# A change to a kernel

A Trainium2 kernel in raw Bass for eight cores. Each change is traced through the code before it is run; then its result is given, and at the end why.

## The inputs

From the reference program:

~~~python
kernel_name = 'mk_seq_preln_d1_jaxref_2048_2ab35a'
def setup_inputs(seed: int = 0):
    np.random.seed(seed)
    _w = jnp.asarray
    def _L0_attn_setup():
        import jax, jax.numpy as jnp
        import numpy as np
        D_MODEL = 2048
        N_QUERY = 4
        N_HEAD = 8
        D_HEAD = D_MODEL // (N_QUERY * N_HEAD)
        D_KV = D_HEAD * N_HEAD
        BATCH, SEQ = (2, 2048)
        key = jax.random.key(seed)
        ks = jax.random.split(key, 5)
        w_scale = 1.0 / np.sqrt(D_MODEL).astype(np.float32)
        x = jax.random.normal(ks[0], (BATCH, SEQ, D_MODEL), jnp.float32)
        Wq = jax.random.normal(ks[1], (D_MODEL, D_MODEL), jnp.float32) * w_scale
        Wk = jax.random.normal(ks[2], (D_KV, D_MODEL), jnp.float32) * w_scale
        Wv = jax.random.normal(ks[3], (D_KV, D_MODEL), jnp.float32) * w_scale
        memory = jax.random.normal(ks[4], (D_KV, D_KV), jnp.float32) * 0.02
        memory_norm = jnp.ones((D_KV, 1), jnp.float32)
        memory_weight = jnp.ones((1,), jnp.float32)
        return dict(x=x, Wq=Wq, Wk=Wk, Wv=Wv, memory=memory, memory_norm=memory_norm, memory_weight=memory_weight)
    _L0_attn_in = _L0_attn_setup()
    def _L0_ffn_setup():
        import jax, jax.numpy as jnp
        import numpy as np
        HIDDEN = 2048
        INTER = 8192
        B, S = (4, 1024)
        def _qmatmul(x, w_int8, scale):
            y = jnp.einsum('bsh,ho->bso', x, w_int8.astype(x.dtype))
            return y * scale
        key = jax.random.key(seed)
        ks = jax.random.split(key, 7)
        x = jax.random.normal(ks[0], (B, S, HIDDEN), dtype=jnp.float32)
        w_gate = jax.random.randint(ks[1], (HIDDEN, INTER), -128, 128, dtype=jnp.int32).astype(jnp.int8)
        w_up = jax.random.randint(ks[2], (HIDDEN, INTER), -128, 128, dtype=jnp.int32).astype(jnp.int8)
        w_down = jax.random.randint(ks[3], (INTER, HIDDEN), -128, 128, dtype=jnp.int32).astype(jnp.int8)
        s_gate = jax.random.uniform(ks[4], (INTER,), dtype=jnp.float32) * 0.02 + 0.001
        s_up = jax.random.uniform(ks[5], (INTER,), dtype=jnp.float32) * 0.02 + 0.001
        s_down = jax.random.uniform(ks[6], (HIDDEN,), dtype=jnp.float32) * 0.02 + 0.001
        return {'x': x, 'w_gate': w_gate, 'w_up': w_up, 'w_down': w_down, 's_gate': s_gate, 's_up': s_up, 's_down': s_down}
    _L0_ffn_in = _L0_ffn_setup()
    _d = {
        "L0_attn_x": _L0_attn_in["x"],
        "L0_attn_Wq": _L0_attn_in["Wq"],
        "L0_attn_Wk": _L0_attn_in["Wk"],
        "L0_attn_Wv": _L0_attn_in["Wv"],
        "L0_attn_memory": _L0_attn_in["memory"],
        "L0_attn_memory_norm": _L0_attn_in["memory_norm"],
        "L0_attn_memory_weight": _L0_attn_in["memory_weight"],
        "L0_ffn_w_gate": _L0_ffn_in["w_gate"],
        "L0_ffn_w_up": _L0_ffn_in["w_up"],
        "L0_ffn_w_down": _L0_ffn_in["w_down"],
        "L0_ffn_s_gate": _L0_ffn_in["s_gate"],
        "L0_ffn_s_up": _L0_ffn_in["s_up"],
        "L0_ffn_s_down": _L0_ffn_in["s_down"],
    }
    _x0 = _d["L0_attn_x"]
    _d["L0_attn_x"] = jax.random.normal(jax.random.fold_in(jax.random.key(seed), 1), (4, 2048, 2048), dtype=_x0.dtype)
    del _x0
    return _d
~~~

## The kernel

This version passes the check below.

~~~python
import contextlib
import numpy as np
import ml_dtypes
import concourse.bass as bass
import concourse.mybir as mybir
from concourse.bass_utils import run_bass_kernel_spmd
F32 = mybir.dt.float32
BF16 = mybir.dt.bfloat16
I8 = mybir.dt.int8
I32 = mybir.dt.int32
AF = mybir.ActivationFunctionType
ALU = mybir.AluOpType
AX = mybir.AxisListType
BF = ml_dtypes.bfloat16
D = 2048
INTER = 8192
EPS = 1e-5
RD = 1.0 / 2048.0
HALF_EXP = 0x1FBD1DF5
BOUND = -1.05 / 8.0
SEM_NAMES = (
    "const", "wv", "wk", "memw", "xs0", "xs1", "xs2", "x1a", "x1b", "out",
    "ring0", "ring1", "ring2", "ring3",
    "bn", "sqrt", "apply", "tr", "trev", "kv", "kvfree", "ksq", "qsq", "vinit", "wcol", "csu",
    "fdone", "ffree", "bias", "sc", "ex", "av", "avfree", "num", "rcp", "pt", "padd", "stat",
    "emin", "eexp", "sigma", "tm", "var2", "sqrt2", "ln2", "th", "fuse", "y", "dve", "pool", "accz",
)
MEM_AT = {6: (0, 0), 9: (0, 1), 12: (0, 2), 15: (0, 3), 22: (1, 0), 25: (1, 1), 28: (1, 2), 31: (1, 3)}
ELU_AT = {p - 1: m for p, m in MEM_AT.items()}
STAT_AT = {7: (0, 0), 10: (0, 1), 13: (0, 2), 16: (0, 3), 23: (1, 0), 26: (1, 1), 29: (1, 2)}
LS_AT = 17
LN2_AT = (18, 19, 20)
V_LS = 24
V_LN = 28
def group_size(key):
    return {"q": 16, "g": 16, "u": 16, "d": 16, "md": 4, "mf": 4}.get(key[0], 1)
def pair_groups(P):
    b, i2 = divmod(P, 16)
    j = i2 + 2
    m = MEM_AT.get(P)
    md = [("md",) + m] if m else []
    mf = [("mf",) + m + (fc,) for fc in range(4)] if m else []
    if b == 0 and j < 16:
        return ([("qn", j - 1, 1)] + md + [("q", j, 0)] + mf[0:2] + [("q", j, 1)] + mf[2:4] + [("qn", j, 0)])
    if P == 14:
        return [("qn", 15, 1)]
    if P == LS_AT:
        return [("ls", 0, 0), ("ls", 0, 1)]
    return md + mf
def ffn_groups(b):
    out = []
    for qt in range(4):
        for it in range(16):
            out += [("g", b, qt, it), ("u", b, qt, it)]
        out += [("d", b, qt, dch) for dch in range(16)]
    return out
PRO_KN = [("kn", m) for m in range(10)]
POST = [("q", 0, 0), ("kn", 10), ("q", 0, 1), ("kn", 11), ("kn", 12), ("qn", 0, 0), ("q", 1, 0), ("kn", 13),
        ("kn", 14), ("kn", 15), ("q", 1, 1), ("qn", 0, 1), ("qn", 1, 0)]
PAIRS = [pair_groups(P) for P in range(32)]
FFN = [ffn_groups(0), ffn_groups(1)]
FFN_ORDER = FFN[0][:V_LS] + [("ls", 1, 0), ("ls", 1, 1)] + FFN[0][V_LS:] + FFN[1]
ORDER = PRO_KN + POST + [g for p in PAIRS for g in p] + FFN_ORDER
GI = {g: i for i, g in enumerate(ORDER)}
FV = {g: v for v, g in enumerate(FFN[0] + FFN[1])}
QI = {(j, b): 2 * j + b for j in range(16) for b in range(2)}
MI = {m: i for i, m in enumerate(MEM_AT.values())}
def steps_of(groups):
    parts = [(g, c) for g in groups for c in range(group_size(g))]
    n = len(parts)
    return [parts[k * n // 16:(k + 1) * n // 16] for k in range(16)]
FILL = [steps_of(p) for p in PAIRS]
DONE = [[g for g, c in FILL[P][k] if c == group_size(g) - 1] for P in range(32) for k in range(16)]
def av_step(kt):
    return {11: 14, 12: 15, 13: 15, 14: 16, 15: 17}.get(kt, kt + 4)
AV_AT = {}
for _P in range(32):
    for _kt in range(16):
        AV_AT.setdefault(16 * _P + av_step(_kt), []).append((_P, _kt))
KV = []
for _i in range(16):
    KV.append(("v", _i))
    if _i % 4 == 3:
        KV += [("k", _i // 4, kc) for kc in range(4)]
KVI = {g: i for i, g in enumerate(KV)}
def unit_of(key):
    return key[1] if key[0] == "q" else 16 + FV[key]
def slot_of(unit):
    return (unit + 2) % 4
def freed_by(unit):
    return ("q", unit, 1) if unit < 16 else (FFN[0] + FFN[1])[unit - 16]
def build_nc():
    nc = bass.Bass("TRN2", target_bir_lowering=False)
    x_d = nc.dram_tensor("x", [2048, D], F32, kind="ExternalInput").ap()
    xt_d = nc.dram_tensor("xt", [16, 128, 1024], F32, kind="ExternalInput").ap()
    wqt_d = nc.dram_tensor("wqt", [16, 128, 2048], F32, kind="ExternalInput").ap()
    wkt_d = nc.dram_tensor("wkt", [4, 128, 2048], F32, kind="ExternalInput").ap()
    wvt_d = nc.dram_tensor("wvt", [128, 8192], F32, kind="ExternalInput").ap()
    mem_d = nc.dram_tensor("memi", [128, 2048], F32, kind="ExternalInput").ap()
    mnorm_d = nc.dram_tensor("mnorm", [128, 512], F32, kind="ExternalInput").ap()
    mw_d = nc.dram_tensor("mw", [128, 1], F32, kind="ExternalInput").ap()
    wf_d = nc.dram_tensor("wf8", [192, 128, 2048], I8, kind="ExternalInput").ap()
    sg_d = nc.dram_tensor("sg", [128, 64], F32, kind="ExternalInput").ap()
    su_d = nc.dram_tensor("su", [128, 64], F32, kind="ExternalInput").ap()
    sd_d = nc.dram_tensor("sd", [128, 16], F32, kind="ExternalInput").ap()
    eyeb_d = nc.dram_tensor("eyeb", [128, 128], BF16, kind="ExternalInput").ap()
    blk_d = nc.dram_tensor("blk", [128, 128], BF16, kind="ExternalInput").ap()
    ones_d = nc.dram_tensor("ones", [128, 128], F32, kind="ExternalInput").ap()
    yt_d = nc.dram_tensor("yt", [16, 128, 1024], F32, kind="ExternalOutput").ap()
    with contextlib.ExitStack() as es:
        def sbt(n, shp, dt):
            return es.enter_context(nc.sbuf_tensor(n, shp, dt))
        def pst(n):
            return es.enter_context(nc.psum_tensor(n, [128, 512], F32))
        eyeb = sbt("eyeb_s", [128, 128], BF16)
        blk = sbt("blk_s", [128, 128], BF16)
        ones = sbt("ones_s", [128, 128], F32)
        mem_s = sbt("mem_s", [128, 4, 512], BF16)
        mnorm = sbt("mnorm_s", [128, 4, 128], BF16)
        mw_s = sbt("mw_s", [128, 1], F32)
        wcol = sbt("wcol", [128, 2], F32)
        epsc = sbt("epsc", [128, 1], F32)
        sg_s = sbt("sg_s", [128, 64], F32)
        su_s = sbt("su_s", [128, 64], F32)
        sd_s = sbt("sd_s", [128, 16], F32)
        bias_s = sbt("bias_s", [128, 64], F32)
        kmq = sbt("kmq", [128, 16], F32)
        kmax = sbt("kmax", [128, 4], F32)
        qm = sbt("qm", [128, 1], F32)
        bnd = sbt("bnd", [128, 1], F32)
        bst = sbt("bst", [128, 2, 24], F32)
        stat = sbt("stat", [128, 2, 8], F32)
        k_fm = sbt("k_fm", [128, 4, 2048], BF16)
        v_tm = sbt("v_tm", [128, 16, 4, 192], BF16)
        q0 = sbt("q0", [128, 16, 512], BF16)
        q1 = sbt("q1", [128, 16, 512], BF16)
        x1a = sbt("x1a", [128, 16, 512], F32)
        x1b = sbt("x1b", [128, 16, 512], F32)
        fused = sbt("fused", [128, 16, 512], BF16)
        ring = sbt("ring", [128, 4, 2048], BF16)
        et = sbt("et", [128, 10, 512], BF16)
        sigma = sbt("sigma", [128, 4, 512], BF16)
        sqb = sbt("sqb", [128, 2, 512], BF16)
        num = sbt("num", [128, 512], BF16)
        den = sbt("den", [128, 512], F32)
        rm = sbt("rm", [128, 512], F32)
        tm = sbt("tm", [128, 2, 512], F32)
        pt = sbt("pt", [128, 512], F32)
        acc = sbt("acc", [128, 2, 512], F32)
        sbank = [pst("ps%d" % i) for i in range(4)]
        avb = [pst("pav0"), pst("pav1")]
        fbank = [pst("pf0"), pst("pf1")]
        tbank = [avb[h][:].bitcast(BF16) for h in range(2)]
        S = {k: es.enter_context(nc.semaphore("s_" + k)) for k in SEM_NAMES}
        qs = [q0, q1]
        x1s = [x1a, x1b]
        lnown = x1b[:].bitcast(BF16).rearrange("p a (h t) -> p (a h) t", h=2)
        lnoth = x1a[:].bitcast(BF16).rearrange("p a (h t) -> p (a h) t", h=2)
        lnq = [lnown[:, 0:16, :], lnown[:, 16:32, :], lnoth[:, 0:16, :], lnoth[:, 16:32, :]]
        wv = q1
        wk = fused[:].rearrange("p a t -> p (a t)").rearrange("p (j f) -> p j f", f=2048)
        ring_flat = ring[:].rearrange("p s f -> p (s f)").bitcast(F32)
        xstage = [ring_flat[:, 0:2048], ring_flat[:, 2048:4096],
                  q0[:].rearrange("p a t -> p (a t)").bitcast(F32)[:, 2048:4096]]
        ringw = [ring[:, s, :].rearrange("p (c m) -> p c m", m=128) for s in range(4)]
        lnst = [et[:, 4 * s:4 * s + 4, :].rearrange("p a t -> p (a t)") for s in range(2)]
        th = et[:, 8:10, :].rearrange("p a t -> p (a t)").bitcast(F32)
        ga = sqb[:, 0, :]
        sig32 = sigma[:].rearrange("p a t -> p (a t)").bitcast(F32)
        nmean = sig32[:, 0:512]
        rstd = sig32[:, 512:1024]
        v_ev = v_tm[:].rearrange("p i a (c d) -> p i a c d", d=64)
        def run_pe(t):
            def transposes(i):
                t.wait_ge(S["apply"], i + 1)
                for h in range(2):
                    if i > 0:
                        t.wait_ge(S["trev"], 2 * i - 1 + h)
                    for c in range(8):
                        cc = 8 * h + c
                        ins = t.transpose(tbank[h][:, c * 128:(c + 1) * 128],
                                          lnst[i % 2][:, cc * 128:(cc + 1) * 128], eyeb[:])
                    ins.then_inc(S["tr"], 1)
            def project_v(i):
                gi = KVI["v", i]
                if i == 0:
                    t.wait_ge(S["wv"], 16)
                t.wait_ge(S["trev"], 2 * i + 2)
                if gi >= 4:
                    t.wait_ge(S["kvfree"], gi - 3)
                for c in range(16):
                    ins = t.matmul(sbank[gi % 4][:], lnq[i // 4][:, c, (i % 4) * 128:(i % 4 + 1) * 128],
                                   wv[:, c, :], start=(c == 0), stop=(c == 15))
                ins.then_inc(S["kv"], 1)
            def project_k(qt, kc):
                gi = KVI["k", qt, kc]
                if qt == 0 and kc == 0:
                    t.wait_ge(S["wk"], 64)
                t.wait_ge(S["kvfree"], gi - 3)
                for c in range(16):
                    ins = t.matmul(sbank[gi % 4][:], wk[:, kc, c * 128:(c + 1) * 128], lnq[qt][:, c, :],
                                   start=(c == 0), stop=(c == 15))
                ins.then_inc(S["kv"], 1)
            def part(key, c):
                kind = key[0]
                gi = GI[key]
                bank = fbank[gi % 2][:]
                n = group_size(key)
                if c == 0 and gi >= 2:
                    t.wait_ge(S["ffree"], gi - 1)
                if kind in ("q", "g", "u", "d"):
                    unit = unit_of(key)
                    if c == 0:
                        t.wait_ge(S["ring%d" % slot_of(unit)], 16 * (unit // 4 + 1))
                    w = ringw[slot_of(unit)][:, c, :]
                    if kind == "q":
                        rhs = lnq[key[2]][:, c, :]
                    elif kind in ("g", "u"):
                        if c == 0 and key[2:] == (0, 0) and kind == "g":
                            t.wait_ge(S["ln2"], 16 * (key[1] + 1))
                        rhs = qs[key[1]][:, c, :]
                    else:
                        if key[3] == 0:
                            t.wait_ge(S["fuse"], 64 * key[1] + 16 * key[2] + c + 1)
                        rhs = fused[:, c, :]
                elif kind == "kn":
                    t.wait_ge(S["ksq"], key[1] + 1)
                    w, rhs = blk[:], sigma[:, key[1] % 4, :]
                elif kind == "qn":
                    t.wait_ge(S["qsq"], QI[key[1:]] + 1)
                    w, rhs = blk[:], sqb[:, key[2], :]
                elif kind == "md":
                    if c == 0:
                        t.wait_ge(S["sigma"], 4 * MI[key[1:3]] + 4)
                    w, rhs = mnorm[:, c, :], sigma[:, c, :]
                elif kind == "mf":
                    w, rhs = mem_s[:, c, key[3] * 128:(key[3] + 1) * 128], sigma[:, c, :]
                else:
                    t.wait_ge(S["stat"], 16 * (key[1] + 1))
                    w, rhs = ones[:], acc[:, key[2], :]
                ins = t.matmul(bank, w, rhs, start=(c == 0), stop=(c == n - 1))
                if c == n - 1:
                    ins.then_inc(S["fdone"], 1)
            def group(key):
                for c in range(group_size(key)):
                    part(key, c)
            def scores(P, k):
                n = 16 * P + k
                kc = P % 4
                q = qs[P // 16]
                if k == 0:
                    t.wait_ge(S["ffree"], GI["q", P % 16, P // 16] + 1)
                if n == 0:
                    t.wait_ge(S["kvfree"], 32)
                if n >= 2:
                    t.wait_ge(S["ex"], 2 * (n - 1))
                t.matmul(sbank[2 * (n % 2)][:], k_fm[0:64, kc, k * 128:(k + 1) * 128], q[0:64, P % 16, :],
                         start=True, stop=True, tile_position=(0, 0))
                t.matmul(sbank[2 * (n % 2) + 1][:], k_fm[64:128, kc, k * 128:(k + 1) * 128], q[64:128, P % 16, :],
                         start=True, stop=True, tile_position=(64, 0)).then_inc(S["sc"], 1)
            def attend(P, kt):
                n = 16 * P + kt
                for s in range(2):
                    t.wait_ge(S["ex"], 2 * n + s + 1)
                    if kt == 0 and P > 0:
                        t.wait_ge(S["avfree"], 2 * P - 1 + s)
                    t.matmul(avb[s][:], v_tm[:, kt, P % 4, 64 * s:64 * s + 128], et[:, (2 * n + s) % 10, :],
                             start=(kt == 0), stop=(kt == 15)).then_inc(S["av"], 1)
            t.wait_ge(S["const"], 16 * 7)
            t.wait_ge(S["memw"], 32)
            transposes(0)
            for i in range(16):
                if i < 15:
                    transposes(i + 1)
                project_v(i)
                if i >= 6:
                    group(("kn", i - 6))
                if i % 4 == 3:
                    for kc in range(4):
                        project_k(i // 4, kc)
            for key in POST:
                group(key)
            t.wait_ge(S["trev"], 32)
            t.wait_ge(S["vinit"], 1)
            for P in range(32):
                for k in range(16):
                    scores(P, k)
                    for key, c in FILL[P][k]:
                        part(key, c)
                    for Pa, kt in AV_AT.get(16 * P + k, ()):
                        attend(Pa, kt)
            for at, key in enumerate(FFN_ORDER):
                group(key)
                if at == 0:
                    attend(31, 14)
                    attend(31, 15)
        def run_dve(v):
            n_own = [0]
            def own(ins):
                n_own[0] += 1
                ins.then_inc(S["dve"], 1)
                return n_own[0]
            v.memset(epsc[:], EPS)
            v.memset(v_tm[:, :, :, 64:128], 1.0).then_inc(S["vinit"], 1)
            v.wait_ge(S["wcol"], 1)
            v.tensor_scalar(out=wcol[:, 1:2], in0=wcol[:, 0:1], scalar1=-1.0, scalar2=1.0,
                            op0=ALU.mult, op1=ALU.add).then_inc(S["csu"], 1)
            v.tensor_scalar(out=sg_s[:], in0=sg_s[:], scalar1=0.5, scalar2=None,
                            op0=ALU.mult).then_inc(S["csu"], 1)
            v.wait_ge(S["csu"], 2)
            v.tensor_tensor(su_s[:], su_s[:], sg_s[:], ALU.mult).then_inc(S["csu"], 1)
            def st(i, c):
                return stat[:, i % 2, c:c + 1]
            def moments(i):
                v.wait_ge(S["xs%d" % (i % 3)], 16 * (i // 3 + 1))
                for c in range(4):
                    ins = v.bn_stats(bst[:, i % 2, 6 * c:6 * c + 6], xstage[i % 3][:, c * 512:(c + 1) * 512])
                n = own(ins)
                v.wait_ge(S["dve"], n)
                v.bn_aggr(stat[:, i % 2, 0:2], bst[:, i % 2, :]).then_inc(S["bn"], 1)
            def normalize(i):
                v.wait_ge(S["sqrt"], i + 1)
                n = own(v.reciprocal(st(i, 3), st(i, 2)))
                v.wait_ge(S["dve"], n)
                n = own(v.scalar_tensor_tensor(out=st(i, 4), in0=st(i, 0), scalar=-1.0, in1=st(i, 3),
                                               op0=ALU.mult, op1=ALU.mult))
                if i >= 2:
                    v.wait_ge(S["tr"], 2 * i - 2)
                v.wait_ge(S["dve"], n)
                v.tensor_scalar(out=lnst[i % 2], in0=xstage[i % 3], scalar1=st(i, 3), scalar2=st(i, 4),
                                op0=ALU.mult, op1=ALU.add).then_inc(S["apply"], 1)
            def k_square(m):
                qt, kc = divmod(m, 4)
                if m >= 4:
                    v.wait_ge(S["fdone"], GI["kn", m - 4] + 1)
                v.wait_ge(S["kvfree"], KVI["k", qt, kc] + 1)
                kk = k_fm[:, kc, qt * 512:(qt + 1) * 512]
                v.tensor_tensor(sigma[:, kc, :], kk, kk, ALU.mult).then_inc(S["ksq"], 1)
            def bias_of(j, b, n):
                P = 16 * b + j
                v.wait_ge(S["ffree"], n)
                n = own(v.tensor_tensor(bnd[:], qm[:], kmax[:, j % 4:j % 4 + 1], ALU.mult))
                v.wait_ge(S["dve"], n)
                n = own(v.tensor_scalar(out=bnd[:].bitcast(I32), in0=bnd[:].bitcast(I32), scalar1=1, scalar2=None,
                                        op0=ALU.logical_shift_right))
                v.wait_ge(S["dve"], n)
                n = own(v.tensor_scalar(out=bnd[:].bitcast(I32), in0=bnd[:].bitcast(I32), scalar1=HALF_EXP,
                                        scalar2=None, op0=ALU.add))
                v.wait_ge(S["dve"], n)
                for s in range(2):
                    for to in range(2):
                        ins = v.tensor_scalar(out=bias_s[64 * to:64 * to + 64, 2 * P + s:2 * P + s + 1],
                                              in0=bnd[64 * s:64 * s + 64, :], scalar1=BOUND, scalar2=None,
                                              op0=ALU.mult)
                ins.then_inc(S["bias"], 1)
            def evacuate(key):
                kind = key[0]
                gi = GI[key]
                bank = fbank[gi % 2][:]
                v.wait_ge(S["fdone"], gi + 1)
                if kind == "kn":
                    m = key[1]
                    v.reduce_max(kmq[:, (m % 4) * 4 + m // 4:(m % 4) * 4 + m // 4 + 1], bank,
                                 axis=AX.X).then_inc(S["ffree"], 1)
                    if m >= 12:
                        v.wait_ge(S["ffree"], gi + 1)
                        own(v.reduce_max(kmax[:, m - 12:m - 11], kmq[:, (m - 12) * 4:(m - 12) * 4 + 4], axis=AX.X))
                elif kind == "q":
                    j, b = key[1:]
                    if j == 0 and b == 1:
                        v.wait_ge(S["kv"], 32)
                    v.tensor_copy(qs[b][:, j, :], bank).then_inc(S["ffree"], 1)
                    if j > 0:
                        v.wait_ge(S["fdone"], GI["qn", j - 1, b] + 1)
                    v.wait_ge(S["ffree"], gi + 1)
                    v.tensor_tensor(sqb[:, b, :], qs[b][:, j, :], qs[b][:, j, :], ALU.mult).then_inc(S["qsq"], 1)
                elif kind == "qn":
                    j, b = key[1:]
                    v.wait_ge(S["dve"], n_own[0])
                    v.reduce_max(qm[:], bank, axis=AX.X).then_inc(S["ffree"], 1)
                    bias_of(j, b, gi + 1)
                elif kind == "md":
                    for c in range(4):
                        ins = v.reciprocal(rm[:, c * 128:(c + 1) * 128], bank[:, c * 128:(c + 1) * 128])
                    ins.then_inc(S["ffree"], 1)
                    v.wait_ge(S["ffree"], gi + 1)
                elif kind == "mf":
                    at = 4 * MI[key[1:3]] + key[3]
                    if at >= 2:
                        v.wait_ge(S["padd"], at - 1)
                    v.scalar_tensor_tensor(out=tm[:, at % 2, :], in0=bank, scalar=wcol[:, 0:1], in1=rm[:],
                                           op0=ALU.mult, op1=ALU.mult).then_inc(S["ffree"], 1)
                elif kind == "ls":
                    if key[2] == 0:
                        v.tensor_scalar(out=nmean, in0=bank, scalar1=-RD, scalar2=None,
                                        op0=ALU.mult).then_inc(S["ffree"], 1)
                    else:
                        v.tensor_scalar(out=rstd, in0=bank, scalar1=RD, scalar2=EPS,
                                        op0=ALU.mult, op1=ALU.add).then_inc(S["ffree"], 1)
                        v.wait_ge(S["ffree"], gi + 1)
                        n = own(v.tensor_tensor(rm[:], nmean, nmean, ALU.mult))
                        v.wait_ge(S["dve"], n)
                        v.tensor_tensor(rstd, rstd, rm[:], ALU.subtract).then_inc(S["var2"], 1)
                elif kind == "g":
                    v.wait_ge(S["th"], 64 * key[1] + 16 * key[2] + key[3] + 1)
                    v.scalar_tensor_tensor(out=ga, in0=th, scalar=1.0, in1=bank, op0=ALU.add,
                                           op1=ALU.mult).then_inc(S["ffree"], 1)
                elif kind == "u":
                    b, qt, it = key[1:]
                    v.wait_ge(S["ffree"], gi)
                    v.scalar_tensor_tensor(out=fused[:, it, :], in0=bank,
                                           scalar=su_s[:, 16 * qt + it:16 * qt + it + 1], in1=ga,
                                           op0=ALU.mult, op1=ALU.mult).then_inc(S["fuse"], 1)
                    v.wait_ge(S["fuse"], 64 * b + 16 * qt + it + 1)
                    v.engine_nop().then_inc(S["ffree"], 1)
                else:
                    b, qt, dch = key[1:]
                    v.scalar_tensor_tensor(out=x1s[b][:, dch, :], in0=bank, scalar=sd_s[:, dch:dch + 1],
                                           in1=x1s[b][:, dch, :], op0=ALU.mult, op1=ALU.add
                                           ).then_inc(S["ffree"], 1)
            def av_out(P):
                if P > 0:
                    v.wait_ge(S["pt"], P)
                v.wait_ge(S["av"], 32 * P + 31)
                v.tensor_scalar(out=num[0:64, :], in0=avb[0][0:64, :], scalar1=wcol[0:64, 1:2], scalar2=None,
                                op0=ALU.mult).then_inc(S["num"], 1)
                v.tensor_copy(den[0:64, :], avb[0][64:128, :]).then_inc(S["avfree"], 1)
                v.wait_ge(S["av"], 32 * P + 32)
                v.tensor_scalar(out=num[64:128, :], in0=avb[1][64:128, :], scalar1=wcol[64:128, 1:2], scalar2=None,
                                op0=ALU.mult).then_inc(S["num"], 1)
                v.tensor_copy(den[64:128, :], avb[1][0:64, :]).then_inc(S["avfree"], 1)
            def den_part(P, c):
                if c == 0:
                    v.wait_ge(S["avfree"], 2 * P + 2)
                v.reciprocal(den[:, c * 128:(c + 1) * 128], den[:, c * 128:(c + 1) * 128]).then_inc(S["rcp"], 1)
            def elu_min(m, i4):
                b, qg = m
                if i4 == 0:
                    prev = MI[m] - 1
                    if prev >= 0:
                        v.wait_ge(S["fdone"], GI[("mf",) + list(MI)[prev] + (3,)] + 1)
                    else:
                        v.wait_ge(S["fdone"], GI["kn", 15] + 1)
                    if b == 1 and qg == 0:
                        v.wait_ge(S["ln2"], 16)
                v.tensor_scalar(out=sigma[:, i4, :], in0=qs[b][:, 4 * qg + i4, :], scalar1=0.0, scalar2=None,
                                op0=ALU.min).then_inc(S["emin"], 1)
            def elu_max(m, i4):
                b, qg = m
                v.wait_ge(S["eexp"], 4 * MI[m] + i4 + 1)
                v.scalar_tensor_tensor(out=sigma[:, i4, :], in0=sigma[:, i4, :], scalar=-1.0,
                                       in1=qs[b][:, 4 * qg + i4, :], op0=ALU.add, op1=ALU.max
                                       ).then_inc(S["sigma"], 1)
            def ln2_scale(b):
                v.wait_ge(S["sqrt2"], b + 1)
                for c in range(4):
                    n = own(v.reciprocal(rstd[:, c * 128:(c + 1) * 128], rstd[:, c * 128:(c + 1) * 128]))
                v.wait_ge(S["dve"], n)
                n = own(v.tensor_tensor(nmean, nmean, rstd, ALU.mult))
                v.wait_ge(S["dve"], n)
            def ln2_chunk(b, c):
                if c == 0:
                    v.wait_ge(S["padd"], 16 * (b + 1))
                n = own(v.tensor_tensor(tm[:, c % 2, :], x1s[b][:, c, :], rstd, ALU.mult))
                v.wait_ge(S["dve"], n)
                v.tensor_tensor(qs[b][:, c, :], tm[:, c % 2, :], nmean, ALU.add).then_inc(S["ln2"], 1)
            v.wait_ge(S["const"], 16 * 7)
            moments(0)
            for i in range(16):
                if i < 15:
                    moments(i + 1)
                normalize(i)
                if i >= 8:
                    evacuate(("kn", i - 8))
                if i >= 5:
                    k_square(i - 5)
            evacuate(("kn", 8))
            evacuate(("kn", 9))
            for m in range(11, 14):
                k_square(m)
            for key in POST:
                evacuate(key)
                if key in (("kn", 10), ("kn", 11)):
                    k_square(key[1] + 4)
            for P in range(32):
                elu = ELU_AT.get(P)
                for k in range(16):
                    for key in DONE[16 * P + k]:
                        evacuate(key)
                    if P > 0:
                        if k == 1:
                            av_out(P - 1)
                        if 4 <= k < 8:
                            den_part(P - 1, k - 4)
                    if elu and 8 <= k < 12:
                        elu_min(elu, k - 8)
                    if elu and 10 <= k < 14:
                        elu_max(elu, k - 10)
                    if P == LS_AT and k == 15:
                        ln2_scale(0)
                    if P in LN2_AT and k >= 10:
                        c = 6 * LN2_AT.index(P) + k - 10
                        if c < 16:
                            ln2_chunk(0, c)
            for at, key in enumerate(FFN_ORDER):
                evacuate(key)
                if at == 0:
                    av_out(31)
                if 1 <= at < 5:
                    den_part(31, at - 1)
                if at == V_LN:
                    ln2_scale(1)
                if V_LN < at <= V_LN + 16:
                    ln2_chunk(1, at - V_LN - 1)
        def run_act(a):
            a.wait_ge(S["const"], 16 * 7)
            a.activation(wcol[:, 0:1], mw_s[:], AF.Sigmoid).then_inc(S["wcol"], 1)
            def root(i):
                a.wait_ge(S["bn"], i + 1)
                a.activation(stat[:, i % 2, 2:3], stat[:, i % 2, 1:2], AF.Sqrt, bias=epsc[:]).then_inc(S["sqrt"], 1)
            def tile_out(i):
                for h in range(2):
                    a.wait_ge(S["tr"], 2 * i + h + 1)
                    a.activation(lnq[i // 4][:, 8 * h:8 * h + 8, (i % 4) * 128:(i % 4 + 1) * 128],
                                 tbank[h].rearrange("p (c t) -> p c t", t=128), AF.Copy).then_inc(S["trev"], 1)
            def kv_out(key):
                gi = KVI[key]
                a.wait_ge(S["kv"], gi + 1)
                if key[0] == "v":
                    a.activation(v_ev[:, key[1], :, 0:3:2, :],
                                 sbank[gi % 4][:].rearrange("p (a c d) -> p a c d", c=2, d=64),
                                 AF.Copy).then_inc(S["kvfree"], 1)
                else:
                    a.activation(k_fm[:, key[2], key[1] * 512:(key[1] + 1) * 512], sbank[gi % 4][:],
                                 AF.Copy).then_inc(S["kvfree"], 1)
            a.wait_ge(S["vinit"], 1)
            root(0)
            for i in range(16):
                if i < 15:
                    root(i + 1)
                tile_out(i)
                if i > 0:
                    kv_out(("v", i - 1))
                    if (i - 1) % 4 == 3:
                        for kc in range(4):
                            kv_out(("k", (i - 1) // 4, kc))
            kv_out(("v", 15))
            for kc in range(4):
                kv_out(("k", 3, kc))
            for P in range(32):
                b, j = divmod(P, 16)
                elu = ELU_AT.get(P)
                for k in range(16):
                    n = 16 * P + k
                    if k == 0:
                        a.wait_ge(S["bias"], QI[j, b] + 1)
                    a.wait_ge(S["sc"], n + 1)
                    for s in range(2):
                        if n >= 5:
                            a.wait_ge(S["av"], 2 * (n - 5) + s + 1)
                        a.activation(et[:, (2 * n + s) % 10, :], sbank[2 * (n % 2) + s][:], AF.Exp,
                                     bias=bias_s[:, 2 * P + s:2 * P + s + 1], scale=0.125).then_inc(S["ex"], 1)
                    if elu and 9 <= k < 13:
                        a.wait_ge(S["emin"], 4 * MI[elu] + k - 9 + 1)
                        a.activation(sigma[:, k - 9, :], sigma[:, k - 9, :], AF.Exp).then_inc(S["eexp"], 1)
                    if P == LS_AT and k == 15:
                        a.wait_ge(S["var2"], 1)
                        a.activation(rstd, rstd, AF.Sqrt).then_inc(S["sqrt2"], 1)
            a.wait_ge(S["csu"], 3)
            for key in FFN_ORDER:
                if key[0] == "g":
                    b, qt, it = key[1:]
                    a.wait_ge(S["fdone"], GI[key] + 1)
                    if GI[key] > GI["g", 0, 0, 0]:
                        a.wait_ge(S["ffree"], GI[key] - 1)
                    a.activation(th, fbank[GI[key] % 2][:], AF.Tanh,
                                 scale=sg_s[:, 16 * qt + it:16 * qt + it + 1]).then_inc(S["th"], 1)
                elif key == ("ls", 1, 1):
                    a.wait_ge(S["var2"], 2)
                    a.activation(rstd, rstd, AF.Sqrt).then_inc(S["sqrt2"], 1)
        def run_pool(g):
            n_own = [0]
            def own(ins):
                n_own[0] += 1
                ins.then_inc(S["pool"], 1)
                return n_own[0]
            def load(unit):
                s = slot_of(unit)
                if unit < 4:
                    g.wait_ge(S["apply"], 14 if s >= 2 else 16)
                else:
                    g.wait_ge(S["fdone"], GI[freed_by(unit - 4)] + 1)
                src = wqt_d[unit] if unit < 16 else wf_d[(unit - 16) % 192]
                g.dma_start(out=ring[:, s, :], in_=src, single_packet=True).then_inc(S["ring%d" % s], 16)
            def pair_sum(P):
                b, c = divmod(P, 16)
                if c == 0:
                    g.wait_ge(S["x1a" if b == 0 else "x1b"], 16)
                g.wait_ge(S["num"], 2 * P + 2)
                g.wait_ge(S["rcp"], 4 * P + 4)
                g.wait_ge(S["pool"], n_own[0])
                n_mem = sum(1 for p in MEM_AT if p <= P)
                n_mom = sum(1 for p in STAT_AT if p <= P)
                if n_mem:
                    g.wait_ge(S["padd"], 4 * n_mem)
                if n_mom:
                    g.wait_ge(S["stat"], 4 * n_mom)
                g.tensor_tensor(pt[:], num[:], den[:], ALU.mult).then_inc(S["pt"], 1)
                g.wait_ge(S["pt"], P + 1)
                own(g.tensor_tensor(x1s[b][:, c, :], x1s[b][:, c, :], pt[:], ALU.add))
            def mem_sum(m):
                b, qg = m
                for fc in range(4):
                    at = 4 * MI[m] + fc
                    g.wait_ge(S["ffree"], GI["mf", b, qg, fc] + 1)
                    g.wait_ge(S["pool"], n_own[0])
                    c = 4 * qg + fc
                    g.tensor_tensor(x1s[b][:, c, :], x1s[b][:, c, :], tm[:, at % 2, :],
                                    ALU.add).then_inc(S["padd"], 1)
            def moments(m):
                b, qg = m
                if m == (1, 0):
                    g.wait_ge(S["fdone"], GI["ls", 0, 1] + 1)
                    g.memset(acc[:], 0.0).then_inc(S["accz"], 1)
                g.wait_ge(S["accz"], b + 1)
                g.wait_ge(S["padd"], 4 * MI[m] + 4)
                for c in range(4 * qg, 4 * qg + 4):
                    g.wait_ge(S["pool"], n_own[0])
                    if c > 0:
                        g.wait_ge(S["stat"], 16 * b + c)
                    xc = x1s[b][:, c, :]
                    own(g.tensor_tensor(pt[:], xc, xc, ALU.mult))
                    own(g.tensor_tensor(acc[:, 0, :], acc[:, 0, :], xc, ALU.add))
                    g.wait_ge(S["pool"], n_own[0])
                    g.tensor_tensor(acc[:, 1, :], acc[:, 1, :], pt[:], ALU.add).then_inc(S["stat"], 1)
            g.dma_start(out=wv[:].rearrange("p c f -> p (c f)"), in_=wvt_d[:], single_packet=True
                        ).then_inc(S["wv"], 16)
            for kc in range(4):
                g.dma_start(out=wk[:, kc, :], in_=wkt_d[kc], single_packet=True).then_inc(S["wk"], 16)
            g.dma_start(out=mem_s[:].rearrange("p c f -> p (c f)"), in_=mem_d[:]).then_inc(S["memw"], 16)
            g.dma_start(out=mnorm[:].rearrange("p c f -> p (c f)"), in_=mnorm_d[:]).then_inc(S["memw"], 16)
            g.memset(acc[:], 0.0).then_inc(S["accz"], 1)
            for unit in range(4):
                load(unit)
            for P in range(32):
                if P < 16:
                    load(P + 4)
                if P > 0:
                    pair_sum(P - 1)
                if P in MEM_AT:
                    mem_sum(MEM_AT[P])
                if P in STAT_AT:
                    moments(STAT_AT[P])
            for unit in range(20, 400):
                load(unit)
                if unit == 21:
                    pair_sum(31)
                    moments((1, 3))
        def run_sync(y):
            for dst, src in ((eyeb, eyeb_d), (blk, blk_d), (ones, ones_d), (sg_s, sg_d), (su_s, su_d),
                             (sd_s, sd_d), (mw_s, mw_d)):
                y.dma_start(out=dst[:], in_=src[:]).then_inc(S["const"], 16)
            for i in range(16):
                if i >= 3:
                    y.wait_ge(S["apply"], i - 2)
                y.dma_start(out=xstage[i % 3], in_=x_d[i * 128:(i + 1) * 128, :]).then_inc(S["xs%d" % (i % 3)], 16)
            y.wait_ge(S["kv"], 32)
            y.dma_start(out=x1a[:], in_=xt_d[:, :, 0:512].rearrange("c p t -> p c t")).then_inc(S["x1a"], 16)
            y.wait_ge(S["fdone"], GI["q", 15, 1] + 1)
            y.dma_start(out=x1b[:], in_=xt_d[:, :, 512:1024].rearrange("c p t -> p c t")).then_inc(S["x1b"], 16)
            for b in range(2):
                for dch in range(16):
                    y.wait_ge(S["ffree"], GI["d", b, 3, dch] + 1)
                    y.dma_start(out=yt_d[dch, :, b * 512:(b + 1) * 512], in_=x1s[b][:, dch, :]
                                ).then_inc(S["out"], 16)
            y.wait_ge(S["out"], 16 * 32)
        with nc.Block() as block:
            block.tensor(run_pe)
            block.vector(run_dve)
            block.scalar(run_act)
            block.sync(run_sync)
            block.gpsimd(run_pool)
    return nc
_NC_CACHE = []
def kernel(L0_attn_x, L0_attn_Wq, L0_attn_Wk, L0_attn_Wv, L0_attn_memory,
           L0_attn_memory_norm, L0_attn_memory_weight, L0_ffn_w_gate,
           L0_ffn_w_up, L0_ffn_w_down, L0_ffn_s_gate, L0_ffn_s_up,
           L0_ffn_s_down):
    x = np.asarray(L0_attn_x, np.float32)
    Wq = np.asarray(L0_attn_Wq, np.float32)
    Wk = np.asarray(L0_attn_Wk, np.float32)
    Wv = np.asarray(L0_attn_Wv, np.float32)
    memory = np.asarray(L0_attn_memory, np.float32)
    mnorm = np.asarray(L0_attn_memory_norm, np.float32)
    mw = np.asarray(L0_attn_memory_weight, np.float32)
    wg8 = np.asarray(L0_ffn_w_gate, np.int8)
    wu8 = np.asarray(L0_ffn_w_up, np.int8)
    wd8 = np.asarray(L0_ffn_w_down, np.int8)
    sg = np.asarray(L0_ffn_s_gate, np.float32)
    su = np.asarray(L0_ffn_s_up, np.float32)
    sd = np.asarray(L0_ffn_s_down, np.float32)
    wqt = np.ascontiguousarray(
        Wq.T.reshape(16, 128, 16, 128).transpose(2, 1, 0, 3).reshape(16, 128, 2048))
    wkt = np.ascontiguousarray(
        Wk.T.reshape(16, 128, 4, 128).transpose(2, 1, 0, 3).reshape(4, 128, 2048))
    wvt = np.ascontiguousarray(
        Wv.T.reshape(16, 128, 512).transpose(1, 0, 2).reshape(128, 8192))
    memt = np.ascontiguousarray(
        memory.reshape(4, 128, 512).transpose(1, 0, 2).reshape(128, 2048))
    mnt = np.ascontiguousarray(np.broadcast_to(
        mnorm[:, 0].reshape(4, 128).T.reshape(128, 4, 1), (128, 4, 128)).reshape(128, 512))
    mwb = np.ascontiguousarray(np.broadcast_to(mw.reshape(1, 1), (128, 1)))
    wgt = wg8.reshape(16, 128, 64, 128).transpose(2, 1, 0, 3).reshape(4, 16, 1, 128, 2048)
    wut = wu8.reshape(16, 128, 64, 128).transpose(2, 1, 0, 3).reshape(4, 16, 1, 128, 2048)
    wgu = np.concatenate([wgt, wut], axis=2).reshape(4, 32, 128, 2048)
    wdt = wd8.reshape(4, 16, 128, 16, 128).transpose(0, 3, 2, 1, 4).reshape(4, 16, 128, 2048)
    wf8 = np.ascontiguousarray(np.concatenate([wgu, wdt], axis=1).reshape(192, 128, 2048))
    sgt = np.ascontiguousarray(sg.reshape(64, 128).T)
    sut = np.ascontiguousarray(su.reshape(64, 128).T)
    sdt = np.ascontiguousarray(sd.reshape(16, 128).T)
    eyeb = np.eye(128, dtype=BF)
    blk = np.zeros((128, 128), BF)
    blk[0:64, 0:64] = 1
    blk[64:128, 64:128] = 1
    ones = np.ones((128, 128), np.float32)
    if not _NC_CACHE:
        _NC_CACHE.append(build_nc())
    nc = _NC_CACHE[0]
    in_maps = []
    for core in range(8):
        b, h = core // 2, core % 2
        xb = x[b]
        if h == 0:
            xc = xb
        else:
            xc = np.concatenate([xb[1024:2048], xb[0:1024]], axis=0)
        xt = np.ascontiguousarray(xc[0:1024].T.reshape(16, 128, 1024))
        in_maps.append(dict(
            x=np.ascontiguousarray(xc), xt=xt, wqt=wqt, wkt=wkt, wvt=wvt, memi=memt,
            mnorm=mnt, mw=mwb, wf8=wf8, sg=sgt, su=sut, sd=sdt,
            eyeb=eyeb, blk=blk, ones=ones))
    res = run_bass_kernel_spmd(nc, in_maps, core_ids=list(range(8)))
    out = np.empty((4, 2048, 2048), np.float32)
    for core in range(8):
        b, h = core // 2, core % 2
        yt = np.asarray(res.results[core]["yt"], np.float32)
        out[b, h * 1024:(h + 1) * 1024, :] = yt.reshape(2048, 1024).T
    return out
~~~

## The check

Each version is built for the chip and then run in the instruction-level simulator with its race detector on. The run must end, and the outputs must be finite and agree with the reference within bounds. A version can fail by a data race, a semaphore race, a deadlock, NaN or inf, wrong values, a read of memory that it has not written, or a refusal by the build. The simulator fills memory that was never written with NaN and refuses most reads of bytes that still belong to an earlier tile.

## Change 1, to the kernel above

~~~diff
--- before.py
+++ after.py
@@ -19,7 +19,7 @@
 HALF_EXP = 0x1FBD1DF5
 BOUND = -1.05 / 8.0
 SEM_NAMES = (
-    "const", "wv", "wk", "memw", "xs0", "xs1", "xs2", "x1a", "x1b", "out",
+    "eye", "mw", "const", "wv", "wk", "memw", "xs0", "xs1", "xs2", "x1a", "x1b", "out",
     "ring0", "ring1", "ring2", "ring3",
     "bn", "sqrt", "apply", "tr", "trev", "kv", "kvfree", "ksq", "qsq", "vinit", "wcol", "csu",
     "fdone", "ffree", "bias", "sc", "ex", "av", "avfree", "num", "rcp", "pt", "padd", "stat",
@@ -183,12 +183,12 @@
                     ins.then_inc(S["tr"], 1)
             def project_v(i):
                 gi = KVI["v", i]
-                if i == 0:
-                    t.wait_ge(S["wv"], 16)
                 t.wait_ge(S["trev"], 2 * i + 2)
                 if gi >= 4:
                     t.wait_ge(S["kvfree"], gi - 3)
                 for c in range(16):
+                    if i == 0 and c % 4 == 0:
+                        t.wait_ge(S["wv"], 4 * c + 16)
                     ins = t.matmul(sbank[gi % 4][:], lnq[i // 4][:, c, (i % 4) * 128:(i % 4 + 1) * 128],
                                    wv[:, c, :], start=(c == 0), stop=(c == 15))
                 ins.then_inc(S["kv"], 1)
@@ -224,6 +224,8 @@
                             t.wait_ge(S["fuse"], 64 * key[1] + 16 * key[2] + c + 1)
                         rhs = fused[:, c, :]
                 elif kind == "kn":
+                    if key[1] == 0:
+                        t.wait_ge(S["const"], 16 * 5)
                     t.wait_ge(S["ksq"], key[1] + 1)
                     w, rhs = blk[:], sigma[:, key[1] % 4, :]
                 elif kind == "qn":
@@ -231,6 +233,7 @@
                     w, rhs = blk[:], sqb[:, key[2], :]
                 elif kind == "md":
                     if c == 0:
+                        t.wait_ge(S["memw"], 32)
                         t.wait_ge(S["sigma"], 4 * MI[key[1:3]] + 4)
                     w, rhs = mnorm[:, c, :], sigma[:, c, :]
                 elif kind == "mf":
@@ -266,8 +269,7 @@
                         t.wait_ge(S["avfree"], 2 * P - 1 + s)
                     t.matmul(avb[s][:], v_tm[:, kt, P % 4, 64 * s:64 * s + 128], et[:, (2 * n + s) % 10, :],
                              start=(kt == 0), stop=(kt == 15)).then_inc(S["av"], 1)
-            t.wait_ge(S["const"], 16 * 7)
-            t.wait_ge(S["memw"], 32)
+            t.wait_ge(S["eye"], 16)
             transposes(0)
             for i in range(16):
                 if i < 15:
@@ -302,13 +304,6 @@
                 return n_own[0]
             v.memset(epsc[:], EPS)
             v.memset(v_tm[:, :, :, 64:128], 1.0).then_inc(S["vinit"], 1)
-            v.wait_ge(S["wcol"], 1)
-            v.tensor_scalar(out=wcol[:, 1:2], in0=wcol[:, 0:1], scalar1=-1.0, scalar2=1.0,
-                            op0=ALU.mult, op1=ALU.add).then_inc(S["csu"], 1)
-            v.tensor_scalar(out=sg_s[:], in0=sg_s[:], scalar1=0.5, scalar2=None,
-                            op0=ALU.mult).then_inc(S["csu"], 1)
-            v.wait_ge(S["csu"], 2)
-            v.tensor_tensor(su_s[:], su_s[:], sg_s[:], ALU.mult).then_inc(S["csu"], 1)
             def st(i, c):
                 return stat[:, i % 2, c:c + 1]
             def moments(i):
@@ -464,7 +459,6 @@
                 n = own(v.tensor_tensor(tm[:, c % 2, :], x1s[b][:, c, :], rstd, ALU.mult))
                 v.wait_ge(S["dve"], n)
                 v.tensor_tensor(qs[b][:, c, :], tm[:, c % 2, :], nmean, ALU.add).then_inc(S["ln2"], 1)
-            v.wait_ge(S["const"], 16 * 7)
             moments(0)
             for i in range(16):
                 if i < 15:
@@ -482,6 +476,15 @@
                 evacuate(key)
                 if key in (("kn", 10), ("kn", 11)):
                     k_square(key[1] + 4)
+            v.wait_ge(S["wcol"], 1)
+            v.tensor_scalar(out=wcol[:, 1:2], in0=wcol[:, 0:1], scalar1=-1.0, scalar2=1.0,
+                            op0=ALU.mult, op1=ALU.add).then_inc(S["csu"], 1)
+            v.wait_ge(S["const"], 16 * 5)
+            v.tensor_scalar(out=sg_s[:], in0=sg_s[:], scalar1=0.5, scalar2=None,
+                            op0=ALU.mult).then_inc(S["csu"], 1)
+            v.wait_ge(S["csu"], 2)
+            v.tensor_tensor(su_s[:], su_s[:], sg_s[:], ALU.mult).then_inc(S["csu"], 1)
+            v.wait_ge(S["csu"], 3)
             for P in range(32):
                 elu = ELU_AT.get(P)
                 for k in range(16):
@@ -513,7 +516,7 @@
                 if V_LN < at <= V_LN + 16:
                     ln2_chunk(1, at - V_LN - 1)
         def run_act(a):
-            a.wait_ge(S["const"], 16 * 7)
+            a.wait_ge(S["mw"], 16)
             a.activation(wcol[:, 0:1], mw_s[:], AF.Sigmoid).then_inc(S["wcol"], 1)
             def root(i):
                 a.wait_ge(S["bn"], i + 1)
@@ -633,8 +636,10 @@
                     own(g.tensor_tensor(acc[:, 0, :], acc[:, 0, :], xc, ALU.add))
                     g.wait_ge(S["pool"], n_own[0])
                     g.tensor_tensor(acc[:, 1, :], acc[:, 1, :], pt[:], ALU.add).then_inc(S["stat"], 1)
-            g.dma_start(out=wv[:].rearrange("p c f -> p (c f)"), in_=wvt_d[:], single_packet=True
-                        ).then_inc(S["wv"], 16)
+            for c in range(4):
+                g.dma_start(out=wv[:, 4 * c:4 * c + 4, :].rearrange("p c f -> p (c f)"),
+                            in_=wvt_d[:, c * 2048:(c + 1) * 2048], single_packet=True).then_inc(S["wv"], 16)
+            g.wait_ge(S["wv"], 64)
             for kc in range(4):
                 g.dma_start(out=wk[:, kc, :], in_=wkt_d[kc], single_packet=True).then_inc(S["wk"], 16)
             g.dma_start(out=mem_s[:].rearrange("p c f -> p (c f)"), in_=mem_d[:]).then_inc(S["memw"], 16)
@@ -657,10 +662,12 @@
                     pair_sum(31)
                     moments((1, 3))
         def run_sync(y):
-            for dst, src in ((eyeb, eyeb_d), (blk, blk_d), (ones, ones_d), (sg_s, sg_d), (su_s, su_d),
-                             (sd_s, sd_d), (mw_s, mw_d)):
-                y.dma_start(out=dst[:], in_=src[:]).then_inc(S["const"], 16)
+            y.dma_start(out=mw_s[:], in_=mw_d[:]).then_inc(S["mw"], 16)
+            y.dma_start(out=eyeb[:], in_=eyeb_d[:]).then_inc(S["eye"], 16)
             for i in range(16):
+                if i == 3:
+                    for dst, src in ((blk, blk_d), (ones, ones_d), (sg_s, sg_d), (su_s, su_d), (sd_s, sd_d)):
+                        y.dma_start(out=dst[:], in_=src[:]).then_inc(S["const"], 16)
                 if i >= 3:
                     y.wait_ge(S["apply"], i - 2)
                 y.dma_start(out=xstage[i % 3], in_=x_d[i * 128:(i + 1) * 128, :]).then_inc(S["xs%d" % (i % 3)], 16)
~~~

### Trace

1. The diff, hunk by hunk.
 - `SEM_NAMES` gains `eye` and `mw`.
 - `project_v(0)`: the single wait `wv >= 16` becomes `wv >= 4*c + 16` at c = 0, 4, 8, 12, inside the accumulation into `sbank[0]`.
 - `part`, kind `kn`: m = 0 waits `const >= 80` before reading `blk`.
 - `part`, kind `md`: c = 0 waits `memw >= 32` before `mnorm`.
 - PE start: the waits `const >= 112` and `memw >= 32` become `eye >= 16`.
 - DVE: the `wcol`/`sg_s`/`su_s` preparation moves from the start to after `POST`, with `const >= 80` and a closing `csu >= 3`. The wait `const >= 112` before `moments(0)` goes.
 - ACT start: `const >= 112` becomes `mw >= 16`.
 - Pool: the one load of `wv` (tensor `q1`) becomes four on semaphore `wv`, then a wait for 64 before the `wk` loads.
 - SP: `mw_s` and `eyeb` load first on their own semaphores; the other five loads are issued at i = 3 on `const`.

2. Names and totals. `eye` and `mw` each have one DMA of +16 and a wait for 16, which is the full count. `const` now has five DMAs, total 80, and both waits on it ask for 80, so nothing short of all five meets them. `memw` has two DMAs and a wait for 32, again the full total. `wv` has four, total 64. The semaphore list grows from 51 to 53 names, under the 256 on the core, of which some are reserved.

3. Slices of `wv`. `wv` is `q1`, [128, 16, 512]. Piece c writes rows 4c to 4c+3, which is 2048 elements per partition, from `wvt_d[:, c*2048:(c+1)*2048]`. Chunk 5 lies in piece 1 and comes from columns 2560 to 3071, as in the single copy. The fp32 source and BF16 destination are a cast, which must go through the Pool queue, and it does. Shapes and layout agree.

4. Does deferring `const` leave a reader without its data? `blk` is read first by `("kn", 0)`, which now waits for 80; `qn` groups come later on PE. `ones` is read by `ls`, also after `kn` 0 in PE order. `sg_s` and `su_s` are read by DVE after `const >= 80`. ACT reads `sg_s` as a Tanh scale only after `a.wait_ge(S["csu"], 3)`. `sd_s` is read by DVE in `d`, after its own wait. `eyeb` has `eye >= 16`, and `mw_s` has `mw >= 16` on ACT. All are covered.

5. Does moving the `wcol` block break a reader? `wcol[:, 0:1]` comes from ACT's Sigmoid, and DVE waits `wcol >= 1` before its first read. `wcol[:, 1:2]` is read in `av_out(0)`, at P = 1, after `csu >= 3`. `mf` reads `wcol[:, 0:1]` later still. The product `su_s * sg_s` stands behind `csu >= 2`, which only both preceding DVE instructions together can reach. `epsc` is read by ACT in `root`, after `vinit >= 1`, posted by the DVE memset that follows the `epsc` memset; that pair is unchanged. This closes.

6. Does `memw` moving to `md` leave `mem_s` exposed? `mf` reads `mem_s`. In `pair_groups`, `md` comes ahead of `mf` both in the mixed list and in `md + mf`, and the first is at P = 6. Each `md` waits for 32, the whole total, so both tensors have landed by then.

7. Can the new waits deadlock? SP issues `mw`, `eye`, x tiles 0, 1, 2, then the five `const` loads, all before its first `apply` wait. So `const` reaches 80 without help from any engine. Pool waits `wv >= 64` on DMAs it has already issued, then loads `wk`; PE needs `wk` only at `project_k(0, 0)` after `project_v(3)`. ACT posts `wcol` as its first act, before DVE asks. The ring loads 0 to 3 wait on `apply` 14 or 16, produced by DVE, which needs `tr` from PE and `sqrt` from ACT; none of these needs a ring load before then. No cycle.

8. Now the four `wv` loads. The lines are
 `for c in range(4): g.dma_start(out=wv[:, 4 * c:4 * c + 4, :]..., single_packet=True).then_inc(S["wv"], 16)`
 with no wait between them; the only Pool wait, for 64, stands after the fourth. So all four may be in flight, each adding 16 to one semaphore. PE asks for 16 before chunks 0 to 3, for 32 before 4 to 7, for 48 before 8 to 11, for 64 before 12 to 15.
 Question: does `wv >= 16` mean that piece 0 has landed?

9. The Trainium skill's DMA page (DMA: Bandwidth & Descriptors) says a Pool-queue DMA runs on SDMA engines that finish independently, each posting +1 behind its own data, and that when two DMAs in flight share a semaphore, early completions of the later one can fill the count of the earlier. Example: piece 0 has 15 of its 16 increments and piece 1 has 1 on a faster engine. The sum is 16, PE passes, and the partitions served by the slow engine of piece 0 are not yet written. The same holds at 32 and 48. Only 64 is safe.

10. Does another line order it? Before c = 0, PE waits `trev >= 2`, which follows x tile 0 through DVE, PE and ACT on the SP queue; it says nothing of `wv`. `g.wait_ge(S["wv"], 64)` holds back Pool's `wk` loads, not PE. Being on one queue does not make a count of 16 mean piece 0: the same page says nothing orders DMAs across the 16 engines and that even one engine's queue orders starts, not writes. `single_packet=True` is not described as a completion order between DMAs. So the waits for 16, 32 and 48 can each be met by a mixture of increments from different DMAs.

11. Comparison with the other DMA semaphores. `wk` waits 64 of 64, `memw` 32 of 32, `const` 80 of 80, `out` 512 of 512. `ring0` to `ring3` have a semaphore per slot, and a slot's next load waits on `fdone` of the group that consumed the previous one. `xs0` to `xs2` are likewise per slot. Nowhere else is a partial count asked of a semaphore with several DMAs outstanding; the `wv` waits are the exception.

12. Weighing. The deferred constants, the moved `wcol` block and the slices close. The fault is in `project_v(0)`: `t.wait_ge(S["wv"], 4 * c + 16)` at c = 0 can be satisfied by increments of four unordered DMAs. It does not need an unlucky schedule to be visible to a race detector, since the missing order is in the program. The unordered read of `wv` against the DMA writes follows from the same wait, so the ambiguous wait is met first. Finite values might still come out right in a run where the pieces land in turn. What remains open is whether the detector takes DMAs of one Pool queue as completing in order, in which case the version would pass. The forecast is a semaphore race at the first `wv` wait.

Verdict before the run: it fails with a semaphore race (chance of passing: 19 in 100).

### Result

The version failed with a semaphore race.

~~~text
SemaphoreRace: PE (I-84) waits for semaphore $103 s_wv >= 16, which can be met by Pool (I-18850) (incremented it to 16) and also by Pool (I-18853) (incremented it to 64): on hardware the wait may pass after either.
~~~

## Trying a fix

Steps 8 to 10 found this fault. PE (I-84) is the wait for `s_wv >= 16` at c = 0; Pool (I-18850) and Pool (I-18853), listed at counts 16 and 64, are two of the four unordered `wv` loads. The repair gives each piece its own semaphore.

~~~diff
--- before.py
+++ after.py
@@ -20,5 +20,5 @@
 BOUND = -1.05 / 8.0
 SEM_NAMES = (
-    "eye", "mw", "const", "wv", "wk", "memw", "xs0", "xs1", "xs2", "x1a", "x1b", "out",
+    "eye", "mw", "const", "wv0", "wv1", "wv2", "wv3", "wk", "memw", "xs0", "xs1", "xs2", "x1a", "x1b", "out",
     "ring0", "ring1", "ring2", "ring3",
     "bn", "sqrt", "apply", "tr", "trev", "kv", "kvfree", "ksq", "qsq", "vinit", "wcol", "csu",
@@ -189,5 +189,5 @@
                 for c in range(16):
                     if i == 0 and c % 4 == 0:
-                        t.wait_ge(S["wv"], 4 * c + 16)
+                        t.wait_ge(S["wv%d" % (c // 4)], 16)
                     ins = t.matmul(sbank[gi % 4][:], lnq[i // 4][:, c, (i % 4) * 128:(i % 4 + 1) * 128],
                                    wv[:, c, :], start=(c == 0), stop=(c == 15))
@@ -639,6 +639,7 @@
             for c in range(4):
                 g.dma_start(out=wv[:, 4 * c:4 * c + 4, :].rearrange("p c f -> p (c f)"),
-                            in_=wvt_d[:, c * 2048:(c + 1) * 2048], single_packet=True).then_inc(S["wv"], 16)
-            g.wait_ge(S["wv"], 64)
+                            in_=wvt_d[:, c * 2048:(c + 1) * 2048], single_packet=True).then_inc(S["wv%d" % c], 16)
+            for c in range(4):
+                g.wait_ge(S["wv%d" % c], 16)
             for kc in range(4):
                 g.dma_start(out=wk[:, kc, :], in_=wkt_d[kc], single_packet=True).then_inc(S["wk"], 16)
~~~

Each of `wv0` to `wv3` receives one DMA of 16, and PE waits for all 16 before the four chunks that the piece holds, so no other load can fill a count. Pool still waits for all four pieces before `wk`. The list grows from 53 to 56 names, below the 256 on the core, of which some are reserved. The new Pool waits are on loads already issued and cannot deadlock. The remaining risk is a fault in the moved constants or `wcol` block that the first message hid; recounting found none. Chance of passing: 90 in 100.

The patched version passed the check.

The run confirms that PE's four waits, each for the one DMA of its piece, leave no race that the check reports; the version was not run on a chip. The patch cures the fault and gives up no overlap: the four loads still go out together, and Pool's four waits ask for what the wait for 64 asked. The price is three more names. The printed code shows no second place to mend.

## Why change 1 failed

The rule that decides the case is in the Trainium skill's DMA page: of two DMAs in flight that share a semaphore, one can fill the other's count, so only the whole total shows what has landed. Before the change one DMA loaded all of `wv`, and PE's wait for 16 was that total.

A chip could be harmed: that page reports stale partitions on trn2 in one test program whose DMAs in flight shared a semaphore, and here PE could multiply by partitions of `wv` not yet landed. This kernel on a chip: not run.

The trace in hindsight. The forecast of a semaphore race at the first `wv` wait was right. Steps 9 and 10 decided it and hold: 15 increments of one piece and 1 of another make 16, and no other line orders them. Step 11 holds too for the printed code. The doubt left in step 12, whether the detector takes DMAs of one Pool queue as completing in order, is settled for this wait: it does not. The patched version passed, so no second fault was hidden behind the first in what the check covers.

To carry over. When one load is split into several DMAs, check whether the consumer waits for a partial count on a semaphore they share; unless each piece has its own semaphore, or the wait is for the whole total, or each later load is ordered after that wait or after the completion of the loads it counts, the wait does not name which piece has landed.
